# Router logits given columns of another PSUM bank, with the attention and router steps of TensorE and ScalarE reordered to match

A Trainium2 kernel in raw Bass, reviewed for correctness before it was run.

## The reference

~~~python
import numpy as np
import jax
import jax.numpy as jnp
def _softmax(x, axis=-1):
    return jax.nn.softmax(x, axis=axis)
def _gelu(x):
    return jax.nn.gelu(x, approximate=True)
def _silu(x):
    return jax.nn.silu(x)
def _sigmoid(x):
    return jax.nn.sigmoid(x)
def _layernorm(x, axis=-1, eps=1e-05):
    m = jnp.mean(x, axis=axis, keepdims=True)
    v = jnp.var(x, axis=axis, keepdims=True)
    return (x - m) / jnp.sqrt(v + eps)
def _scatter_add(tgt, idx, src, axis=0):
    return tgt.at[idx].add(src)
def _segment_sum(src, seg, n):
    return jax.ops.segment_sum(src, seg, n)
kernel_name = 'mk_flamingo_gated_d1_seqx_r4_52eeda'
def setup_inputs(seed: int=0):
    np.random.seed(seed)
    _w = jnp.asarray
    def _rec_inputs():
        import jax
        import jax.numpy as jnp
        _rk = jax.random.key(seed)
        x = -0.0003929 + 0.9999 * jax.random.normal(jax.random.fold_in(_rk, 1), (16, 256, 256), jnp.float32)
        _lenS = 256 - jax.random.randint(jax.random.fold_in(_rk, 7), (16,), 0, max(1, 256 // 4) + 1, jnp.int32)
        _lenS2 = 256 - jax.random.randint(jax.random.fold_in(_rk, 8), (16,), 0, max(1, 256 // 4) + 1, jnp.int32)
        _ctx_768P = jax.random.normal(jax.random.fold_in(_rk, 11), (16, 16, 192), jnp.float32)
        _ctx_768c = jax.random.dirichlet(jax.random.fold_in(_rk, 511), 0.3 * jnp.ones((16,), jnp.float32), (16, 256))
        _ctx_768t = jnp.einsum('bsk,bkd->bsd', _ctx_768c, _ctx_768P)
        _ctx_768t = _ctx_768t * jax.lax.rsqrt(jnp.mean(jnp.square(_ctx_768t)) + 1e-12) * 0.953939
        ctx_768 = -7.36909e-05 + 0.999899 * (_ctx_768t + 0.3 * jax.random.normal(jax.random.fold_in(_rk, 611), (16, 256, 192), jnp.float32))
        _g = jax.random.normal(jax.random.fold_in(_rk, 9001), (2, 1), jnp.float32)
        _g = jnp.sign(_g) * jnp.maximum(jnp.abs(_g), 1.0) + (_g == 0) * 1.0
        g_xattn = _g[0]
        g_ffn = _g[1]
        return (x, ctx_768, g_xattn, g_ffn)
    x, ctx_768, g_xattn, g_ffn = _rec_inputs()
    def _L0_xattn_setup():
        import jax, jax.numpy as jnp
        import numpy as np
        EPS = 1e-08
        key = jax.random.key(seed)
        kv, kt, k1, k2, k3, k4 = jax.random.split(key, 6)
        B, S = (16, 256)
        VD, TD, H = (256, 192, 128)
        visual_features = jax.random.normal(kv, (B, S, VD), dtype=jnp.float32)
        text_features = jax.random.normal(kt, (B, S, TD), dtype=jnp.float32)
        Wv = jax.random.normal(k1, (H, VD), dtype=jnp.float32) * (1.0 / np.sqrt(VD))
        bv = jax.random.normal(k2, (H,), dtype=jnp.float32) * 0.01
        Wt = jax.random.normal(k3, (H, TD), dtype=jnp.float32) * (1.0 / np.sqrt(TD))
        bt = jax.random.normal(k4, (H,), dtype=jnp.float32) * 0.01
        return {'visual_features': visual_features, 'text_features': text_features, 'Wv': Wv, 'bv': bv, 'Wt': Wt, 'bt': bt}
    _L0_xattn_all = _L0_xattn_setup()
    _L0_xattn_in = {k: v for k, v in _L0_xattn_all.items() if k in ('Wv', 'bv', 'Wt', 'bt')}
    del _L0_xattn_all
    def _L0_ffn_setup():
        import jax, jax.numpy as jnp
        import numpy as np
        B, S, D = (4, 1024, 256)
        H = 1024
        RH = 256
        E = 16
        K = 2
        NS = 1
        def _swiglu(x, w1, w2, w3):
            return jax.nn.silu(x @ w1) * (x @ w2) @ w3
        key = jax.random.key(seed)
        ks = jax.random.split(key, 9)
        s = 0.02
        return {'x': jax.random.normal(ks[0], (B, S, D), dtype=jnp.float32), 'router_w': jax.random.normal(ks[1], (D, E), dtype=jnp.float32) * s, 'expert_bias': jnp.zeros((E,), dtype=jnp.float32), 'shared_w1': jax.random.normal(ks[2], (NS, D, H), dtype=jnp.float32) * s, 'shared_w2': jax.random.normal(ks[3], (NS, D, H), dtype=jnp.float32) * s, 'shared_w3': jax.random.normal(ks[4], (NS, H, D), dtype=jnp.float32) * s, 'routed_w1': jax.random.normal(ks[5], (E, D, RH), dtype=jnp.float32) * s, 'routed_w2': jax.random.normal(ks[6], (E, D, RH), dtype=jnp.float32) * s, 'routed_w3': jax.random.normal(ks[7], (E, RH, D), dtype=jnp.float32) * s}
    _L0_ffn_all = _L0_ffn_setup()
    _L0_ffn_in = {k: v for k, v in _L0_ffn_all.items() if k in ('router_w', 'expert_bias', 'shared_w1', 'shared_w2', 'shared_w3', 'routed_w1', 'routed_w2', 'routed_w3')}
    del _L0_ffn_all
    return {'x': x, 'ctx_768': ctx_768, 'g_xattn': g_xattn, 'g_ffn': g_ffn, 'L0_xattn_Wv': _L0_xattn_in['Wv'], 'L0_xattn_bv': _L0_xattn_in['bv'], 'L0_xattn_Wt': _L0_xattn_in['Wt'], 'L0_xattn_bt': _L0_xattn_in['bt'], 'L0_ffn_router_w': _L0_ffn_in['router_w'], 'L0_ffn_expert_bias': _L0_ffn_in['expert_bias'], 'L0_ffn_shared_w1': _L0_ffn_in['shared_w1'], 'L0_ffn_shared_w2': _L0_ffn_in['shared_w2'], 'L0_ffn_shared_w3': _L0_ffn_in['shared_w3'], 'L0_ffn_routed_w1': _L0_ffn_in['routed_w1'], 'L0_ffn_routed_w2': _L0_ffn_in['routed_w2'], 'L0_ffn_routed_w3': _L0_ffn_in['routed_w3']}
def reference(x, ctx_768, g_xattn, g_ffn, L0_xattn_Wv, L0_xattn_bv, L0_xattn_Wt, L0_xattn_bt, L0_ffn_router_w, L0_ffn_expert_bias, L0_ffn_shared_w1, L0_ffn_shared_w2, L0_ffn_shared_w3, L0_ffn_routed_w1, L0_ffn_routed_w2, L0_ffn_routed_w3):
    import jax
    import jax.numpy as jnp
    def _L0_xattn_ref(visual_features, text_features, Wv, bv, Wt, bt):
        import jax, jax.numpy as jnp
        import numpy as np
        EPS = 1e-08
        v = jnp.einsum('bsd,hd->bsh', visual_features, Wv) + bv
        t = jnp.einsum('bsd,hd->bsh', text_features, Wt) + bt
        dots = jnp.einsum('bih,bjh->bij', v, t)
        vn = jnp.linalg.norm(v, axis=-1)
        tn = jnp.linalg.norm(t, axis=-1)
        denom = jnp.maximum(vn[:, :, None] * tn[:, None, :], EPS)
        return dots / denom
    def _L0_ffn_ref(x, router_w, expert_bias, shared_w1, shared_w2, shared_w3, routed_w1, routed_w2, routed_w3):
        import jax, jax.numpy as jnp
        import numpy as np
        B, S, D = (4, 1024, 256)
        H = 1024
        RH = 256
        E = 16
        K = 2
        NS = 1
        def _swiglu(x, w1, w2, w3):
            return jax.nn.silu(x @ w1) * (x @ w2) @ w3
        shared_out = jnp.sum(jax.vmap(lambda w1, w2, w3: _swiglu(x, w1, w2, w3))(shared_w1, shared_w2, shared_w3), axis=0)
        scores = jax.nn.sigmoid(x @ router_w)
        sel_scores = scores + expert_bias
        _, top_idx = jax.lax.top_k(sel_scores, K)
        top_scores = jnp.take_along_axis(scores, top_idx, axis=-1)
        gates = jnp.sum(jax.nn.one_hot(top_idx, E, dtype=scores.dtype) * top_scores[..., None], axis=-2)
        xf = x.reshape(-1, D)
        gf = gates.reshape(-1, E).T
        def body(acc, ws):
            w1, w2, w3, g = ws
            return (acc + _swiglu(xf, w1, w2, w3) * g[:, None], None)
        routed_out, _ = jax.lax.scan(body, jnp.zeros_like(xf), (routed_w1, routed_w2, routed_w3, gf))
        return shared_out + routed_out.reshape(x.shape)
    x = x + jnp.tanh(g_xattn[0]) * _L0_xattn_ref(_layernorm(x, axis=-1), ctx_768, L0_xattn_Wv, L0_xattn_bv, L0_xattn_Wt, L0_xattn_bt)
    x = x + jnp.tanh(g_ffn[0]) * _L0_ffn_ref(_layernorm(x, axis=-1), L0_ffn_router_w, L0_ffn_expert_bias, L0_ffn_shared_w1, L0_ffn_shared_w2, L0_ffn_shared_w3, L0_ffn_routed_w1, L0_ffn_routed_w2, L0_ffn_routed_w3)
    return x
_drawn_inputs = setup_inputs
def setup_inputs(seed=0):
    import zlib
    import numpy as np
    out = dict(_drawn_inputs(seed))
    spreads = {'L0_ffn_expert_bias': (0.0, 0.548)}
    factors = {'L0_xattn_bv': 8.0,
     'L0_xattn_bt': 45.38,
     'L0_ffn_router_w': 6.001,
     'L0_ffn_routed_w1': 4.494,
     'L0_ffn_routed_w2': 4.444,
     'L0_ffn_routed_w3': 4.441,
     'L0_ffn_shared_w1': 3.619,
     'L0_ffn_shared_w2': 3.582,
     'L0_ffn_shared_w3': 3.586}
    for name, (base, spread) in spreads.items():
        noise = np.random.default_rng([zlib.crc32(name.encode()), seed]).standard_normal(out[name].shape)
        drawn = base * np.exp(spread * noise) if base else spread * noise
        out[name] = jnp.asarray(drawn.astype(out[name].dtype))
    for name, factor in factors.items():
        out[name] = (out[name] * factor).astype(out[name].dtype)
    return out
~~~

## The kernel before

This version passed the check below.

Parts that the change does not touch are left out, as marked.

~~~python
import concourse.bass as bass
from concourse import mybir
from contextlib import ExitStack
P = 128
def flamingo_block(nc, x, x_t, ctx_t, g_xattn, g_ffn, wv_t, bv, wt_t, bt, router_w, expert_bias,
                   shared_w1, shared_w2, shared_w3, routed_w1, routed_w2, routed_w3, out):
    F32, F16, I32, U32 = mybir.dt.float32, mybir.dt.float16, mybir.dt.int32, mybir.dt.uint32
    ALU = mybir.AluOpType
    ACT = mybir.ActivationFunctionType
    AX = mybir.AxisListType
    ds = bass.ds
    B, S, D = x.shape
    TOK = B * S
    NT = TOK // P
    CW = 512
    TPC = CW // P
    NC = TOK // CW
    KD = D // P
    TD = ctx_t.shape[0]
    KT = TD // 2
    H = wv_t.shape[1]
    E = router_w.shape[1]
    SH = shared_w1.shape[2]
    J = SH // P
    RH = routed_w1.shape[2]
    PARTS = 2
    PR = P // PARTS
    NRUN = -(-((2 * TOK + E * (PR - 1)) // PR) // PARTS)
    NRUN += NRUN % 2
    NBLK = -(-NRUN // 8) * 8
    NW = NBLK // 4
    WE = 2 * KD * RH + (RH // P) * D
    WH = WE // 2
    W3E = 2 * KD * RH
    WSH = 2 * KD * SH + J * D
    W3S = 2 * KD * SH
    WSCALE = 64.0
    LN_EPS = 1e-5
    INV_EPS = 1e8
    TINY = 1e-30
    x_tiles = x.rearrange("b s d -> (b s) d").rearrange("(t p) d -> p t d", p=P)
    out_tiles = out.rearrange("b s d -> (b s) d").rearrange("(t p) d -> p t d", p=P)
    xrow = nc.dram_tensor("xrow", (TOK, D), F32, kind="Internal").ap()
    xtd = nc.dram_tensor("xtd", (NC * P, 2 * KD * CW), F16, kind="Internal").ap()
    slot_token = nc.dram_tensor("slot_token", (P * NBLK, 1), I32, kind="Internal").ap()
    yrow = nc.dram_tensor("yrow", (NRUN * P, D), F32, kind="Internal").ap()
    xrow_tiles = xrow.rearrange("(t p) d -> p t d", p=P)
    ctx = ExitStack()
    with ctx:
        def sb(name, shape, dt):
            return ctx.enter_context(nc.sbuf_tensor(name, shape, dt))
        def sem(name):
            return ctx.enter_context(nc.semaphore(name))
        X = sb("X", [P, NT, D], F32)
        WR = sb("WR", [P, E * 2 * WE], F16)
        WS = sb("WS", [P, 2, WSH], F16)
        XTC = sb("XTC", [P, 2, 2, KD, CW], F16)
        GS = sb("GS", [P, 2, 2, CW], F16)
        SIL = sb("SIL", [P, 2, CW], F32)
        G = sb("G", [P, 2, CW], F32)
        STAGE = sb("STAGE", [P, 2, WE], F32)
        ROWS = sb("ROWS", [P, 8, D], F32)
        XG = ROWS[:, 0:4, :]
        YS = ROWS[:, 4:8, :]
        YG = ROWS[:, :, :].rearrange("p (t k) d -> p t k d", k=2)
        XTB = sb("XTB", [P, 4, 2, KD, P], F16)
        GT = sb("GT", [P, 2, 2, RH // P, P], F16)
# ... lines 68 to 74 left out
        LTS = sb("LTS", [P, P], F32)
# ... lines 76 to 116 left out
        SHST = arena([WSH])
        TT = arena([TOK])
        SQT = arena([2, CW])
        XT01 = arena([2 * KD, CW])
        VT = arena([CW])
        SQV = arena([CW])
        M = arena([TPC, D])
        SLOT = 2 * WE
        arena_at[0] = E * SLOT - 2 * 2 * TOK
        CTX_FROM = -(-arena_at[0] // SLOT)
        CTX = arena([2, TOK])
        rows_f = ROWS[:, :, :].rearrange("p a b -> p (a b)").rearrange("p (s k n) -> p s k n", s=2, k=KD)
        XT = [XT01[:, 0:KD, :], XT01[:, KD:2 * KD, :], rows_f[:, 0], rows_f[:, 1], SIL[:, :, :], G[:, :, :]]
        SDROW = GS[:, :, :, :].rearrange("p a b n -> p (a b n)").bitcast(F32)
        BVR = GT[:, :, :, :, :].rearrange("p a b k n -> p (a b k n)").bitcast(F32)[:, 0:H]
# ... lines 132 to 135 left out
        XHL = stage_f[:, TPC * D + KD * CW:TPC * D + 2 * KD * CW].bitcast(F16)\
# ... lines 137 to 141 left out
        SCS = arena([NT, E])
        SEL = arena([NT, E])
        EQ = arena([NT, E])
        RE = arena([NT, E])
        OH0 = arena([NT, E])
        OH1 = arena([NT, E])
        OHS = arena([NT, E])
        INCA = arena([NT // 2 + NT, E])
        INCB = arena([NT // 2 + NT, E])
        PA = arena([NT, E])
        PB = arena([NT, E])
        UNDER = -(-arena_at[0] // SLOT)
# ... lines 154 to 156 left out
        CUT_ORDER = [(e - 1, raw_slot(e)) for e in range(CTX_FROM, E)] + [(E - 1, STAGE[:, 0, :])]
        EARLY = len(CUT_ORDER) - 1
        CUT_ORDER += [(e - 1, raw_slot(e)) for e in range(UNDER + 1, CTX_FROM - 1)] + [(CTX_FROM - 2, STAGE[:, 1, :])]
        LATE = len(CUT_ORDER)
        CUT_ORDER += [(e - 1, raw_slot(e)) for e in range(1, UNDER)] + [(UNDER - 1, STAGE[:, 0, :])]
        assert sorted(e for e, _ in CUT_ORDER) == list(range(E))
        OH = [OH0, OH1]
# ... lines 164 to 177 left out
        bank = [ctx.enter_context(nc.psum_tensor(f"bank{i}", [P, CW], F32)) for i in range(8)]
        HIDDEN = ((bank[2], bank[5]), (bank[0], bank[1]))
        SHARED_ROWS = (bank[3], bank[4])
        XB = (bank[2], bank[5])
        GB = (bank[3], bank[6])
        YB = (bank[4], bank[7])
        GATED = ((GS[:, 0, 0, :], GS[:, 0, 1, :]), (GS[:, 1, 0, :], GS[:, 1, 1, :]),
# ... lines 185 to 228 left out
        added = sem("added")
        cos_done = sem("cos_done")
        s2 = sem("s2")
        s2_aggr = sem("s2_aggr")
# ... lines 233 to 242 left out
        lt_mm = sem("lt_mm")
        lt_out = sem("lt_out")
        st_rows = sem("st_rows")
        st_xt = sem("st_xt")
# ... lines 247 to 262 left out
        s_glo0 = sem("s_glo0")
        s_base = sem("s_base")
        products = sem("products")
        bef_ready = sem("bef_ready")
        word_mm = sem("word_mm")
        ld_raw = [sem(f"ld_raw{i}") for i in range(E)]
        w_hi = sem("w_hi")
        w_lo = sem("w_lo")
        odd_w12 = sem("odd_w12")
        odd_w3 = sem("odd_w3")
        xg = [sem(f"xg{i}") for i in range(4)]
        b_tx = sem("b_tx")
        b_xhi = sem("b_xhi")
        b_xlo = sem("b_xlo")
        b_h = sem("b_h")
        b_sil = sem("b_sil")
        b_g = sem("b_g")
        b_tg = sem("b_tg")
        b_ghi = sem("b_ghi")
        b_glo = sem("b_glo")
        b_y = sem("b_y")
        b_yev = sem("b_yev")
        st_y = [sem(f"st_y{i}") for i in range(4)]
        yg = [sem(f"yg{i}") for i in range(4)]
        cmb = sem("cmb")
        st_out = sem("st_out")
        NSMALL = 3 * 16
        CTX_PARTS = (0, CW, 2 * CW, 4 * CW, 6 * CW, 8 * CW)
        WP = WSH // NC
        LAST = NC - 1
        HW = CW // 2
        NORM_TILES = ((0, NT // 4), (NT // 4, NT))
        FILL = 8
        NCA = NC // 2
        NSA = NCA * J
        POOL_FROM, POOL_TO = 2, J + 1
        def blocks_in_slot(u):
            return (NRUN - u + 3) // 4
        EX = 4
        NSE = NSA + EX
        def based(c):
            return c + 1 if c < NCA else c + 2
        CUTS = [0] * (J + 5) + [2, 1] * 10 + [1] * 2 + [0]
        assert len(CUTS) == NSE and sum(CUTS) == 2 * E
        FIRST, LEFT = NSE + 4, NC * J - 1 - (NSE + 4)
        TILES = {FIRST + q: (q + 1) * NT // LEFT - q * NT // LEFT for q in range(LEFT)}
        assert sum(TILES.values()) == NT
        def odd_half(w, b):
            e = (w >> (4 * (b % 4 + 2))) & (E - 1)
            return WR[:, :].rearrange("p (e h n) -> p e h n", e=E, h=2)[:, ds(e, 1), :, :]\
                .rearrange("p a h n -> p (a h) n")
        block = ctx.enter_context(nc.Block())
        @block.sync
        def _(sp):
            sp.dma_start(wt[:, :, :], wt_t.rearrange("(k p) h -> p k h", p=KT)).then_inc(ld_text, 16)
            sp.dma_start(btc[:, :], bt.rearrange("(p o) -> p o", o=1)).then_inc(ld_text, 16)
            xt_k = x_t.rearrange("(k p) n -> p k n", p=P)
            def load_xt(c):
                sp.dma_start(XT[c % 6], xt_k[:, :, c * CW:(c + 1) * CW]).then_inc(ld_xt[c], 16)
            ctx_k = ctx_t.rearrange("(k p) n -> p k n", p=KT)
            def load_ctx(i):
                part = slice(CTX_PARTS[i], CTX_PARTS[i + 1])
                sp.dma_start(CTX[0:KT, :, part], ctx_k[:, :, part]).then_inc(ld_ctx[i], 16)
            def load_x(i):
                sp.dma_start(X[:, i * (NT // 4):(i + 1) * (NT // 4), :],
                             x_tiles[:, i * (NT // 4):(i + 1) * (NT // 4), :]).then_inc(ld_x[i], 16)
            load_ctx(0)
# ... lines 330 to 410 left out
        def _(pool):
# ... lines 412 to 439 left out
            def add_attention(c):
                for u in range(2):
                    pool.wait_ge(cos_done, c * 2 + (u + 1))
                    xs = X[:, ds(c * TPC + 2 * u, 2), :]
                    pool.tensor_tensor(xs, xs, M[:, 2 * u:2 * u + 2, :], ALU.add).then_inc(added, 1)
# ... lines 445 to 463 left out
            def scatter(t):
                u = t // 4 % 2
                if t >= 8 and t % 4 == 0:
                    pool.wait_ge(scat[u], t // 8 * (8 * 16))
                for k in range(2):
                    pool.indirect_dma_start(out=slot_token, in_=tokid[:, t:t + 1], in_offset=None,
                                            out_offset=bass.IndirectOffsetOnAxis(
                                                ap=sloti[:, k, t:t + 1].bitcast(U32), axis=0))\
# ... lines 472 to 479 left out
            def fetch(b):
                u = b % 4
                if b >= 4:
                    pool.wait_ge(b_tx, b - 3)
                pool.indirect_dma_start(out=XG[:, u, :], out_offset=None, in_=xrow,
                                        in_offset=bass.IndirectOffsetOnAxis(
                                            ap=idx[:, b:b + 1].bitcast(U32), axis=0)).then_inc(xg[u], 16)
# ... lines 487 to 491 left out
            def bring(t):
# ... lines 493 to 495 left out
                for k in range(2):
                    pool.indirect_dma_start(out=YG[:, u, k, :], out_offset=None, in_=yrow,
                                            in_offset=bass.IndirectOffsetOnAxis(
                                                ap=posi[:, k, t:t + 1].bitcast(U32), axis=0))\
# ... lines 500 to 503 left out
        def _(act):
# ... lines 505 to 527 left out
            def deviation_rows(i):
# ... lines 529 to 531 left out
                last.then_inc(sdrow_ready, 1)
            def lead_v(c, first=False):
                act.wait_ge(v_mm, c + 1)
                if not first:
                    act.wait_ge(n_mm, c)
                act.activation(SQV, bank[5][:, :], ACT.Square).then_inc(v_sqr, 1)
                if not first:
                    act.wait_ge(dot, c * 2)
                act.activation(VT, bank[5][:, :], ACT.Copy, scale=tg[:, 0:1]).then_inc(v_sq, 1)
            def lead_norm(c, first=False):
                act.wait_ge(n_mm, c + 1)
                if not first:
                    act.wait_ge(rv_ready, c)
                act.activation(vn[:, :], bank[2][:, 0:TPC], ACT.Sqrt).then_inc(vn_sq, 1)
            def scales(c, first=False):
                act.wait_ge(rv_ready, c + 1)
                act.wait_ge(rb, c + 1)
                for u in range(2):
                    if not first:
                        act.wait_ge(added, c * 2 + (u - 1))
                    for i in range(2):
                        last = act.activation(M[:, 2 * u + i, :], bank[6][:, u * D:(u + 1) * D], ACT.Copy,
                                              scale=rv[:, 2 * u + i:2 * u + i + 1])
                    last.then_inc(m_ready, 1)
            def lag(c, first=False):
                for u in range(2):
                    act.wait_ge(t2, c * 2 + (u + 1))
                    if u == 0 and not first:
                        act.wait_ge(lt_mm, c)
                        act.wait_ge(hl2, c)
# ... lines 562 to 564 left out
                    act.activation(XHL[:, 0, :, u * D:(u + 1) * D], half, ACT.Copy).then_inc(x2t, 1)
            def logits(c, at, first=False):
                act.wait_ge(lt_mm, c + 1)
                if not first:
                    act.wait_ge(r_mm, c)
                act.activation(LTS[:, :], at, ACT.Copy).then_inc(lt_out, 1)
            def weights_hi(c):
                act.activation(WS[:, 0, ds(c * WP, WP)], SHST[:, ds(c * WP, WP)], ACT.Copy, scale=WSCALE)\
                    .then_inc(ws_hi, 1)
            def deviation(c):
                act.wait_ge(ve2_ready, c + 1)
                act.activation(sd2[:, :], ve2[:, :], ACT.Sqrt).then_inc(sd2_ready, 1)
            text(0)
            text(1)
            text(2)
            text(3)
            deviation1(0)
            text(4)
            text(5)
            act.wait_ge(sdrow_zero, 1)
            deviation_rows(0)
            text(6)
            lead_v(0, True)
            text(7)
            act.wait_ge(t_norm, NC)
            act.activation(tn[:, :], bank[2][:, 0:NT], ACT.Sqrt).then_inc(t_sqrt, 1)
            lead_norm(0, True)
            scales(0, True)
            deviation1(1)
            lead_v(1)
            deviation_rows(1)
            lead_norm(1)
            deviation(0)
            scales(1)
            lag(0, True)
            act.wait_ge(ld_shared, 48)
            weights_hi(0)
            weights_hi(1)
            lead_v(2)
            logits(0, bank[1][:, 0:P], True)
            lead_norm(2)
            deviation(1)
            weights_hi(2)
            with act.Fori(2, LAST) as c:
                scales(c)
                lag(c - 1)
                lead_v(c + 1)
                logits(c - 1, bank[1][:, 0:P])
                lead_norm(c + 1)
                deviation(c)
                weights_hi(c + 1)
            scales(LAST)
            lag(LAST - 1)
            def silu(n, j, first=False):
                a = j % 2
                act.wait_ge(s_h, n + 1)
                if not first:
                    act.wait_ge(s_g, n - 1)
                act.activation(SIL[:, a, :], HIDDEN[a][0][:, :], ACT.Silu, scale=1.0 / WSCALE).then_inc(s_sil, 1)
            def hidden_hi(n, j):
                a = j % 2
                act.wait_ge(s_g, n + 1)
                if n >= 3:
                    act.wait_ge(s_y, n - 2)
                act.activation(GATED[n % 3][0], G[:, a, :], ACT.Copy).then_inc(s_ghi, 1)
            def routed_hi(m, h):
                e, raw = CUT_ORDER[m]
                if h == 0:
                    act.wait_ge(ld_raw[m], 48)
                    if m >= 1:
                        act.wait_ge(w_lo, 2 * m - 1)
                act.activation(WR[:, e * SLOT + h * WH:e * SLOT + (h + 1) * WH], raw[:, h * WH:(h + 1) * WH],
                               ACT.Copy, scale=WSCALE).then_inc(w_hi, 1)
            act.preload_act_table(ACT.Silu)
            silu(0, 0, True)
            act.preload_act_table(ACT.Sqrt)
            deviation(LAST)
            act.preload_act_table(ACT.Silu)
            logits(LAST - 1, bank[6][:, 0:P])
            silu(1, 1, True)
            hidden_hi(0, 0)
            hidden_hi(1, 1)
            lag(LAST)
            silu(2, 2)
            logits(LAST, bank[6][:, P:2 * P])
            hidden_hi(2, 2)
            silu(3, 3)
# ... lines 652 to 669 left out
            def x_hi(b):
# ... lines 671 to 673 left out
                act.activation(XTB[:, b % 4, 0], XB[b % 2][:, 0:KD * P].rearrange("p (k n) -> p k n", k=KD), ACT.Copy)\
                    .then_inc(b_xhi, 1)
            def r_silu(b, u, first=False):
                act.wait_ge(b_h, b + 1)
                if not first:
                    act.wait_ge(b_g, b - 1)
                act.activation(SIL[:, u, 0:RH], bank[u][:, 0:RH], ACT.Silu, scale=1.0 / WSCALE).then_inc(b_sil, 1)
            def g_hi(b, u, first=False):
                act.wait_ge(b_tg, b + 1)
                if not first:
                    act.wait_ge(b_y, b - 1)
                act.activation(GT[:, u, 0], GB[u][:, 0:RH].rearrange("p (k n) -> p k n", k=RH // P), ACT.Copy)\
                    .then_inc(b_ghi, 1)
            def odd_second(b, w, first=False):
                if not first:
                    act.wait_ge(b_y, b - 1)
                act.activation(W3[:, b % 2], odd_half(w, b)[:, :, W3E:WE], ACT.Copy).then_inc(odd_w3, 1)
# ... lines 691 to 726 left out
        def _(dve):
# ... lines 728 to 737 left out
            def variances(i):
                tiles = slice(*NORM_TILES[i])
                dve.tensor_tensor(gsum[:, tiles], st[:, tiles, 1], st[:, tiles, 4], ALU.subtract)
                link1(dve.tensor_tensor(var1[:, tiles], st[:, tiles, 2], st[:, tiles, 5], ALU.add))
                dve.tensor_scalar(gsum[:, tiles], gsum[:, tiles], 0.5, None, ALU.mult)
                link1(dve.tensor_scalar(var1[:, tiles], var1[:, tiles], 1.0 / D, LN_EPS, ALU.mult, ALU.add))
                link1(dve.tensor_tensor(rstd1[:, tiles], gsum[:, tiles], gsum[:, tiles], ALU.mult))
                dve.tensor_tensor(var1[:, tiles], var1[:, tiles], rstd1[:, tiles], ALU.add).then_inc(ve1_ready, 1)
            def inverse_deviations(i):
                tiles = slice(*NORM_TILES[i])
                dve.wait_ge(sd1_ready, i + 1)
                link1(dve.reciprocal(rstd1[:, tiles], tmp1[:, tiles]))
                dve.tensor_scalar(clip1[:, tiles], rstd1[:, tiles], INV_EPS, None, ALU.mult).then_inc(clip1_ready, 1)
            def inverse_norm(c, first=False):
                dve.wait_ge(vn_sq, c + 1)
                if not first:
                    dve.wait_ge(m_ready, c * 2)
                dve.tensor_scalar(vn[:, :], vn[:, :], TINY, None, ALU.max).then_inc(rv_own, 1)
                dve.wait_ge(rv_own, c + 1)
                dve.reciprocal(rv[:, :], vn[:, :]).then_inc(rv_ready, 1)
            def attend(c):
                for u in range(2):
                    dve.wait_ge(dot, c * 2 + (u + 1))
                    dve.wait_ge(m_ready, c * 2 + (u + 1))
                    for i in range(2):
                        last = dve.scalar_tensor_tensor(out=M[:, 2 * u + i, :], in0=M[:, 2 * u + i, :],
                                                        scalar=clip1[:, ds(c * TPC + (2 * u + i), 1)],
                                                        in1=bank[u][:, i * D:(i + 1) * D],
                                                        op0=ALU.min, op1=ALU.mult)
                    last.then_inc(cos_done, 1)
            def statistics2(c):
                for u in range(2):
# ... lines 770 to 775 left out
            def deviations2(c):
# ... lines 777 to 781 left out
                dve.wait_ge(s2_aggr, c + 1)
                dve.tensor_scalar(ve2[:, :], mv2[:, :, 1], LN_EPS, None, ALU.add).then_inc(ve2_ready, 1)
            def normalise2(c, first=False):
                dve.wait_ge(sd2_ready, c + 1)
                dve.reciprocal(rs2[:, :], sd2[:, :]).then_inc(s2_rs, 1)
                dve.wait_ge(s2_rs, c + 1)
                if not first:
                    dve.wait_ge(t2, c * 2)
                    dve.wait_ge(st_rows, c * 16)
# ... lines 791 to 802 left out
            dve.wait_ge(tanh_done, 1)
            dve.tensor_scalar(tgs[:, :], tg[:, 1:2], 1.0 / WSCALE, None, ALU.mult).then_inc(tgs_done, 1)
            dve.wait_ge(cs_mm, 1)
            for k in range(KD):
# ... lines 807 to 814 left out
            dve.wait_ge(t_sqrt, 1)
            link1(dve.tensor_scalar(tn[:, :], tn[:, :], TINY, None, ALU.max))
            dve.reciprocal(rt[:, :], tn[:, :]).then_inc(rt_ready, 1)
            inverse_norm(0, True)
# ... lines 819 to 850 left out
            PADT = NT // 2
            PADE = E // 2
# ... lines 853 to 915 left out
            def block_experts(ends):
# ... lines 917 to 919 left out
                link(dve.tensor_reduce(bef[:, :], ended[:, :, :], AX.X, ALU.add))
                dve.tensor_scalar(bef[:, :], bef[:, :], float(E - 1), None, ALU.min).then_inc(bef_ready, 1)
            def block_words():
                dve.wait_ge(word_mm, 1)
                dve.tensor_copy(blk_word[:, :], bank[6][0:1, 0:PARTS * NW]).then_inc(routed_ok, 1)
            def add_shared(c, combined=None, steps=J):
                dve.wait_ge(s_y, c * J + steps)
                if combined is not None:
                    dve.wait_ge(cmb, combined)
                for k in range(TPC):
# ... lines 930 to 933 left out
            def add_routed(t, slot, count, chunks):
# ... lines 935 to 937 left out
                for k in range(2):
                    if k == 1:
                        dve.wait_ge(cmb, t * 2 + 1)
                    dve.scalar_tensor_tensor(out=xs, in0=YG[:, slot, k, :], scalar=gate[:, k, ds(t, 1)],
                                             in1=xs, op0=ALU.mult, op1=ALU.add).then_inc(cmb, 1)
            def gate_hidden(n, j, first=False, pool=None):
                a = j % 2
                dve.wait_ge(s_sil, n + 1)
                if not first:
                    dve.wait_ge(s_ghi, n - 1)
                if pool is not None:
                    dve.wait_ge(s_glo0, pool)
                elif not first:
                    dve.wait_ge(s_glo, n - 1 if n - 2 < POOL_FROM else n - 1 - (POOL_TO - POOL_FROM))
                dve.scalar_tensor_tensor(out=G[:, a, :], in0=HIDDEN[a][1][:, :], scalar=1.0 / WSCALE,
# ... lines 953 to 958 left out
            def routed_lo(m, h):
                e, raw = CUT_ORDER[m]
                at = e * SLOT + h * WH
                dve.wait_ge(w_hi, m * 2 + (h + 1))
                if m >= 1 and h == 0:
                    dve.wait_ge(w_lo, 2 * m)
                dve.scalar_tensor_tensor(out=WR[:, at + WE:at + WE + WH], in0=raw[:, h * WH:(h + 1) * WH],
# ... lines 966 to 1023 left out
            def x_lo(b):
                dve.wait_ge(b_xhi, b + 1)
                dve.tensor_tensor(XTB[:, b % 4, 1], XB[b % 2][:, 0:KD * P].rearrange("p (k n) -> p k n", k=KD),
                                  XTB[:, b % 4, 0], ALU.subtract).then_inc(b_xlo, 1)
            def gated(b, u, first=False):
                dve.wait_ge(b_sil, b + 1)
                if not first:
                    dve.wait_ge(b_tg, b - 1)
                dve.scalar_tensor_tensor(out=G[:, u, 0:RH], in0=bank[u][:, RH:2 * RH], scalar=1.0 / WSCALE,
# ... lines 1033 to 1037 left out
            def rows(b):
# ... lines 1039 to 1042 left out
                dve.tensor_copy(YS[:, u, :], YB[b % 2][:, 0:D]).then_inc(b_yev, 1)
            def odd_first(b, w, first=False):
                if not first:
                    dve.wait_ge(b_h, b - 1)
                dve.tensor_copy(W12[:, b % 2], odd_half(w, b)[:, :, 0:W3E]).then_inc(odd_w12, 1)
# ... lines 1048 to 1109 left out
        def _(pe):
# ... lines 1111 to 1137 left out
            def deviation_rows(i):
# ... lines 1139 to 1141 left out
                                        tmp1[:, c * TPC:(c + 1) * TPC], ident[:, :])
                last.then_inc(sd_t, 1)
            def values(c, first=False):
                pe.wait_ge(ld_xt[c], 16)
                if first:
                    pe.wait_ge(wv_ready, 1)
                    pe.wait_ge(bv4_ready, 1)
                else:
                    pe.wait_ge(v_sq, c)
                for k in range(KD):
                    pe.matmul(bank[5][:, :], wv[:, k, :], XT[c % 6][:, k, :], start=(k == 0), stop=False,
                              skip_group_check=True)
                pe.wait_ge(sdrow_ready, 1 if c < 2 else 2)
                for i in range(TPC):
                    last = pe.matmul(bank[5][:, i * P:(i + 1) * P], BV4[:, i, :], SDROW[:, c * P:(c + 1) * P],
                                     start=False, stop=(i == TPC - 1), skip_group_check=True)
                last.then_inc(v_mm, 1)
            def row_norms(c, first=False):
                if first:
                    pe.wait_ge(rt_ready, 1)
                else:
                    pe.wait_ge(m_ready, c * 2)
                for i in range(TPC):
                    last = pe.matmul(bank[6][:, i * P:(i + 1) * P], rt[:, ds(c * TPC + i, 1)].to_broadcast([P, P]),
                                     ident[:, :], start=True, stop=True)
                last.then_inc(rb, 1)
            def v_norms(c, first=False):
                pe.wait_ge(v_sqr, c + 1)
                pe.wait_ge(t_sqrt, 1) if first else pe.wait_ge(vn_sq, c)
                for k in range(TPC):
                    last = pe.matmul(bank[2][:, k:k + 1], SQV[:, k * P:(k + 1) * P], ones[:, 0:1],
                                     start=True, stop=True)
                last.then_inc(n_mm, 1)
            def dots(c, first=False, logits=None):
                pe.wait_ge(v_sq, c + 1)
                for u in range(2):
                    if not first:
                        pe.wait_ge(cos_done, c * 2 + (u - 1))
                    if u == 1 and logits is not None:
                        pe.wait_ge(lt_out, logits + 1)
                    for i in range(2):
                        last = pe.matmul(bank[u][:, i * D:(i + 1) * D], VT[:, (2 * u + i) * P:(2 * u + i + 1) * P],
                                         TT[:, ds(c * CW + u * S, S)], start=True, stop=True)
                    last.then_inc(dot, 1)
            def transpose2(c):
                pe.wait_ge(xl2, c + 1)
                for u in range(2):
                    if c == 0:
                        pe.wait_ge(sdrow_ready, 2)
                    else:
                        pe.wait_ge(x2t, c * 2 + (u - 1))
                    for k in range(KD):
                        for i in range(2):
                            last = pe.transpose(bank[3 + u][:, k * D + i * P:k * D + (i + 1) * P],
                                                XL2[:, 2 * u + i, k * P:(k + 1) * P], ident[:, :])
                    last.then_inc(t2, 1)
            def router(c, at):
                pe.wait_ge(x2f, c * 2 + 2)
                for k in range(KD):
                    for i in range(TPC):
                        last = pe.matmul(at[32 * i:32 * i + 32, :], rw[:, k, :], X2T[:, k, i * P:(i + 1) * P],
                                         start=(k == 0), stop=(k == KD - 1), tile_position=(0, 32 * i))
                last.then_inc(lt_mm, 1)
            def router_rows(c):
                pe.wait_ge(lt_out, c + 1)
                pe.matmul(bank[7][:, ds(c * (TPC * E), TPC * E)], LTS[:, :],
                          ident[:, :].rearrange("p (i s) -> p i s", s=32)[:, :, 0:E],
                          start=True, stop=True).then_inc(r_mm, 1)
            text(0)
            text(1)
            pe.wait_ge(ld_small, NSMALL)
            column_sums()
            text(2)
            text(3)
            text(4)
            text(5)
            deviation_rows(0)
            text(6)
            values(0, True)
            text(7)
            t_norms(LAST)
            dots(0, True)
            v_norms(0, True)
            row_norms(0, True)
            values(1)
            deviation_rows(1)
            row_norms(1)
            v_norms(1)
            dots(1)
            values(2)
            transpose2(0)
            pe.wait_ge(cos_done, 4)
            router(0, bank[1][:, 0:P])
            row_norms(2)
            v_norms(2)
            for c in range(2, LAST):
                router_rows(c - 2)
                dots(c, logits=c - 2)
                transpose2(c - 1)
                values(c + 1)
                pe.wait_ge(cos_done, c * 2 + 2)
                router(c - 1, bank[1][:, 0:P])
                row_norms(c + 1)
                v_norms(c + 1)
            dots(LAST, logits=LAST - 2)
            router_rows(LAST - 2)
            transpose2(LAST - 1)
            def ranks():
                pe.wait_ge(ohs_ready, 1)
                pe.matmul(bank[6][:, :], before[:, :], OHS.rearrange("p a b -> p (a b)"), start=True, stop=True)\
                    .then_inc(rank, 1)
                pe.wait_ge(sig, 1)
                pe.matmul(bank[7][:, :], ones[:, :], OHS.rearrange("p a b -> p (a b)"), start=True, stop=True)\
                    .then_inc(rank, 1)
            def words():
                pe.wait_ge(bef_ready, 1)
                for s in range(PARTS):
                    last = pe.matmul(bank[6][0:1, s * NW:(s + 1) * NW], bef[0:NBLK, s:s + 1], pack[0:NBLK, :],
                                     start=True, stop=True)
                last.then_inc(word_mm, 1)
            def hidden(n, u, j, first=False, load=None, products=(0, 1)):
                a = j % 2
                if load is not None:
                    pe.wait_ge(ld_xtc[u], load)
                if not first:
                    pe.wait_ge(s_g, n - 1)
                for w in products:
                    acc = HIDDEN[a][w]
                    for k in range(KD):
                        at = (w * KD + k) * SH + j * P
                        for m, (wx, xx) in enumerate(((0, 0), (0, 1), (1, 0))):
                            last = pe.matmul(acc[:, :], WS[:, wx, at:at + P], XTC[:, u, xx, k, :],
                                             start=(k == 0 and m == 0), stop=(k == KD - 1 and m == 2))
                if 1 in products:
                    last.then_inc(s_h, 1)
            def shared_rows(n, j, evacuated=None, half=None):
                a = j % 2
                if isinstance(n, int) and POOL_FROM <= n < POOL_TO:
                    pe.wait_ge(s_glo0, n + 1 - POOL_FROM)
                elif isinstance(n, int) and n < POOL_FROM:
                    pe.wait_ge(s_glo, n + 1)
                else:
                    pe.wait_ge(s_glo, n + (1 - (POOL_TO - POOL_FROM) + (half or 0)))
                if evacuated is not None:
                    pe.wait_ge(s_base, evacuated)
                at = W3S + j * D
                for i in range(TPC) if half is None else (2 * half, 2 * half + 1):
                    acc = SHARED_ROWS[i // 2][:, (i % 2) * D:(i % 2 + 1) * D]
                    for m, (gx, wx) in enumerate(((0, 0), (0, 1), (1, 0))):
                        last = pe.matmul(acc, GATED[n % 3][gx][:, i * P:(i + 1) * P], WS[:, wx, at:at + D],
                                         start=(n in (NSE, n - j) and m == 0 and i % 2 == 0),
                                         stop=((j == J - 1 or n == NSE - 1) and m == 2),
                                         skip_group_check=True)
                last.then_inc(s_y, 1)
            def late_rows(n):
                shared_rows(n, n % J, based(n // J - 1) if n % J == 0 and n > 0 else None)
            def steps(start, end, with_routing=False):
                for n in range(start, end):
                    c, j = n // J, n % J
                    hidden(n, c % 2, j, load=(c // 2 * 16 + 16) if j == 0 else None)
                    late_rows(n - 2)
                    if with_routing and n == 7:
                        ranks()
                    if with_routing and n == 13:
                        words()
            pe.wait_ge(ws_lo, NC)
# ... lines 1308 to 1310 left out
            pe.wait_ge(m_ready, 2 * NC)
            router(LAST - 1, bank[6][:, 0:P])
            pe.wait_ge(cos_done, 2 * NC)
            hidden(1, 0, 1, first=True)
            hidden(2, 0, 2)
            router_rows(LAST - 1)
            transpose2(LAST)
            hidden(3, 0, 3)
            router(LAST, bank[6][:, P:2 * P])
            pe.wait_ge(x2t, 2 * NC)
            late_rows(0)
# ... lines 1322 to 1325 left out
            LAST_WORD = (NRUN - 1) // 4 * 4 - 2
# ... lines 1327 to 1340 left out
            def block_hidden(b, e):
# ... lines 1342 to 1346 left out
                for k in range(KD):
# ... lines 1348 to 1350 left out
                    for m, (xx, w) in enumerate(((0, hi), (0, lo), (1, hi))):
                        for s in range(PARTS):
                            part = slice(s * PR, (s + 1) * PR)
                            last = pe.matmul(bank[u][part, :], XTB[:, b % 4, xx, k, part], w[s],
                                             start=(k == 0 and m == 0), stop=(k == KD - 1 and m == 2),
                                             tile_position=(0, s * PR))
                last.then_inc(b_h, 1)
# ... lines 1358 to 1364 left out
            def block_rows(b, e):
# ... lines 1366 to 1370 left out
                for k in range(RH // P):
# ... lines 1372 to 1374 left out
                    for m, (gx, w) in enumerate(((0, hi), (0, lo), (1, hi))):
                        for s in range(PARTS):
                            part = slice(s * PR, (s + 1) * PR)
                            last = pe.matmul(YB[u][part, 0:D], GT[:, u, gx, k, part], w[s],
                                             start=(k == 0 and m == 0), stop=(k == RH // P - 1 and m == 2),
                                             tile_position=(0, s * PR))
                last.then_inc(b_y, 1)
# ... lines 1382 to 1413 left out
_INS = ["x", "x_t", "ctx_t", "g_xattn", "g_ffn", "wv_t", "bv", "wt_t", "bt", "router_w", "expert_bias",
        "shared_w1", "shared_w2", "shared_w3", "routed_w1", "routed_w2", "routed_w3"]
def kernel(x, ctx_768, g_xattn, g_ffn, L0_xattn_Wv, L0_xattn_bv, L0_xattn_Wt, L0_xattn_bt, L0_ffn_router_w,
# ... lines 1417 to 1423 left out
    given = [x, x.reshape(-1, x.shape[-1]).T, ctx_768.transpose(2, 0, 1).reshape(ctx_768.shape[2], -1), g_xattn, g_ffn,
             np.asarray(L0_xattn_Wv).T, L0_xattn_bv, np.asarray(L0_xattn_Wt).T, L0_xattn_bt,
             L0_ffn_router_w, L0_ffn_expert_bias, L0_ffn_shared_w1, L0_ffn_shared_w2, L0_ffn_shared_w3,
             L0_ffn_routed_w1, L0_ffn_routed_w2, L0_ffn_routed_w3]
    nc = bacc.Bacc("TRN2", target_bir_lowering=False, num_devices=1)
    arrays, args = {}, []
    for name, a in zip(_INS, given):
        a = np.ascontiguousarray(a)
        arrays[f"in_{name}"] = a
        args.append(nc.dram_tensor(f"in_{name}", a.shape, mybir.dt.from_np(a.dtype), kind="ExternalInput").ap())
    args.append(nc.dram_tensor("out", tuple(x.shape), mybir.dt.float32, kind="ExternalOutput").ap())
# ... lines 1435 to 1438 left out
~~~

## The change

The router's transposed logits used to borrow the first 128 columns of `bank[1]`, which tied them to the attention products. They now go to `ROUTED = bank[2][:, P:2 * P]`, beside the four row-norm columns, so `dots` and `router` no longer wait on each other's bank. TensorE can then issue the next chunk's products, values and norms ahead of the router. ScalarE evacuates the next `v` before the lagging transposes and takes the norm before the logits.

~~~diff
--- before.py
+++ after.py
@@ -292,8 +292,9 @@
         LAST = NC - 1
         HW = CW // 2
         NORM_TILES = ((0, NT // 4), (NT // 4, NT))
         FILL = 8
+        ROUTED = bank[2][:, P:2 * P]
         NCA = NC // 2
         NSA = NCA * J
         POOL_FROM, POOL_TO = 2, J + 1
         def blocks_in_slot(u):
@@ -595,23 +596,23 @@
             deviation_rows(1)
             lead_norm(1)
             deviation(0)
             scales(1)
+            lead_v(2)
             lag(0, True)
+            lead_norm(2)
+            logits(0, ROUTED, True)
             act.wait_ge(ld_shared, 48)
             weights_hi(0)
             weights_hi(1)
-            lead_v(2)
-            logits(0, bank[1][:, 0:P], True)
-            lead_norm(2)
             deviation(1)
             weights_hi(2)
             with act.Fori(2, LAST) as c:
                 scales(c)
+                lead_v(c + 1)
                 lag(c - 1)
-                lead_v(c + 1)
-                logits(c - 1, bank[1][:, 0:P])
                 lead_norm(c + 1)
+                logits(c - 1, ROUTED)
                 deviation(c)
                 weights_hi(c + 1)
             scales(LAST)
             lag(LAST - 1)
@@ -1171,15 +1172,13 @@
                 for k in range(TPC):
                     last = pe.matmul(bank[2][:, k:k + 1], SQV[:, k * P:(k + 1) * P], ones[:, 0:1],
                                      start=True, stop=True)
                 last.then_inc(n_mm, 1)
-            def dots(c, first=False, logits=None):
+            def dots(c, first=False):
                 pe.wait_ge(v_sq, c + 1)
                 for u in range(2):
                     if not first:
                         pe.wait_ge(cos_done, c * 2 + (u - 1))
-                    if u == 1 and logits is not None:
-                        pe.wait_ge(lt_out, logits + 1)
                     for i in range(2):
                         last = pe.matmul(bank[u][:, i * D:(i + 1) * D], VT[:, (2 * u + i) * P:(2 * u + i + 1) * P],
                                          TT[:, ds(c * CW + u * S, S)], start=True, stop=True)
                     last.then_inc(dot, 1)
@@ -1196,8 +1195,10 @@
                                                 XL2[:, 2 * u + i, k * P:(k + 1) * P], ident[:, :])
                     last.then_inc(t2, 1)
             def router(c, at):
                 pe.wait_ge(x2f, c * 2 + 2)
+                if not isinstance(c, int) or 0 < c < LAST - 1:
+                    pe.wait_ge(lt_out, c)
                 for k in range(KD):
                     for i in range(TPC):
                         last = pe.matmul(at[32 * i:32 * i + 32, :], rw[:, k, :], X2T[:, k, i * P:(i + 1) * P],
                                          start=(k == 0), stop=(k == KD - 1), tile_position=(0, 32 * i))
@@ -1229,22 +1230,20 @@
             v_norms(1)
             dots(1)
             values(2)
             transpose2(0)
-            pe.wait_ge(cos_done, 4)
-            router(0, bank[1][:, 0:P])
             row_norms(2)
             v_norms(2)
+            router(0, ROUTED)
             for c in range(2, LAST):
+                dots(c)
+                values(c + 1)
                 router_rows(c - 2)
-                dots(c, logits=c - 2)
                 transpose2(c - 1)
-                values(c + 1)
-                pe.wait_ge(cos_done, c * 2 + 2)
-                router(c - 1, bank[1][:, 0:P])
                 row_norms(c + 1)
                 v_norms(c + 1)
-            dots(LAST, logits=LAST - 2)
+                router(c - 1, ROUTED)
+            dots(LAST)
             router_rows(LAST - 2)
             transpose2(LAST - 1)
             def ranks():
                 pe.wait_ge(ohs_ready, 1)
~~~

## The check

The check is the build for the chip, then a run in the instruction-level simulator with its race detector on. The run must end, and the outputs must be finite and agree with the reference within bounds. The ways it can end:

A. it passes
B. a data race: two accesses to the same memory (SBUF, PSUM or DRAM) that nothing orders, a PSUM bank conflict among them
C. a semaphore race: a wait that different increments can meet, or an increment or clear that is not ordered with a wait and can change what the wait sees
D. deadlock or hang: instructions wait on each other for ever, whether the build finds the cycle, the simulator stops, or the run times out
E. NaN or inf turns up in an output or on the way
F. wrong values: finite, but they differ from the reference by more than the check allows
G. a read of memory that was never written or still holds another tile's data, or an access out of bounds
H. the build refuses the kernel: no space, an operand or instruction that the hardware rules do not allow, or a check of the builder such as low-precision accumulation
I. the chip stops the program with an error

## The review, before the run

With TOK = 4096, NC = 8 and LAST = 7. The TensorE loop and the ScalarE `Fori` both run c = 2..6. ROUTED carries `router(0)` to `router(5)`; chunks 6 and 7 still use `bank[6]`.

**`bank[2]`, least trusted.** In the loop it now has two TensorE writers: `v_norms` into columns 0..3 and `router` into columns 128..255. In the loop it has two ScalarE readers: `lead_norm` through `bank[2][:, 0:TPC]`, and `logits`. All of them cover all four quadrants.

The pairs that are ordered:
- `router(c-1)` after the `logits(c-2)` read: the new `pe.wait_ge(lt_out, c)` gives it.
- `v_norms(c+2)` after the `logits(c-1)` read: `v_norms` waits `v_sqr >= c+3`. That comes from `lead_v(c+2)`, which follows `logits(c-1)` on ScalarE.
- `v_norms(c+1)` after the `lead_norm(c)` read: `pe.wait_ge(vn_sq, c)`.
- The first `hidden` on `bank[2]` after the last reads: `router_rows(5)` waits `lt_out >= 6`, and `lead_norm(7)` precedes `logits(5)` on ScalarE.

The remaining pair is `router(c-1)` writing against `lead_norm(c+1)` reading.
- TensorE runs `v_norms(c + 1)`, then `router(c - 1, ROUTED)`. ScalarE runs `lag(c - 1)`, `lead_norm(c + 1)`, `logits(c - 1, ROUTED)`.
- `lead_norm(c+1)` waits `n_mm >= c+2`, which `v_norms(c+1)` posts before the router starts. It does not wait for the router.
- `router(c-1)` waits `x2f >= 2c` and `lt_out >= c-1`. `x2f` appears to be raised by the X2T copy in the elided lines of `lag`, ahead of `lead_norm`. Nothing in `router` waits `vn_sq >= c+2`.

First instance, in the prologue: `router(0, ROUTED)` starts once `x2f` is 2, with no `lt_out` wait. ScalarE then still has the last XHL copy of `lag(0)` and `lead_norm(2)` to run. That copy is 512 elements, roughly half a microsecond. `router(0)` is eight matmuls of 128 columns, so the norm read probably falls inside the router's writes. The same pair returns on all five loop trips.

The columns are disjoint, so no value is overwritten. However, the Trainium skill's PSUM page says that a TensorE write and a ScalarE read of one bank and quadrant collide even on disjoint columns. It asks for ordering by bank and quadrant, not by address. The old code kept the router in `bank[1]` behind `cos_done`, and the norms alone in `bank[2]`. The missing order is a wait for `vn_sq >= c+2` before `router(c-1)`.

**Accumulation bits.** Each `v_norms` matmul has `start=True` and clears bits across the bank. The router's k = 0 and k = 1 passes are contiguous on TensorE, and its four outputs lie in separate quadrants. Cleared bits leave finished logits intact. Safe.

**`bank[0]`, `bank[1]`.** Only `dots` writes them and `attend` reads them in this phase, held by `cos_done`. Dropping the `lt_out` wait and the extra `cos_done` waits is sound, and `cos_done >= 2 * NC` still precedes `hidden(1, ...)`.

**X2T and LTS.** `lag(c)` waits `lt_mm >= c`, and `logits(c)` waits `r_mm >= c`. Both are unchanged and satisfiable.

**Deadlock.**
- `lead_v(c+1)`, now ahead of `lag(c-1)`, needs `dots(c)`, `values(c+1)` and `v_norms(c)`. All precede `transpose2(c-1)` on TensorE, and none needs `lag(c-1)`.
- `row_norms(c+1)` needs `scales(c)`, which is earlier on ScalarE.
- `router_rows(c-2)` needs `logits(c-2)` from the previous trip.
- `lead_norm(c+1)` still follows `lag(c-1)`, so VectorE faces no new cycle.

**Counts.** `lt_mm`, `lt_out` and `r_mm` still rise once per chunk. The router wait applies for c = 1..5 only, and `router(6)` uses `bank[6]` behind `m_ready`.

**Shapes and numerics.** ROUTED is 128 columns, like the old slice. The arithmetic is unchanged, and every column read has been written.

The residual chance of passing is that the detector compares bytes rather than banks.

A 0.14, B 0.79, C 0.01, D 0.03, E 0.00, F 0.01, G 0.01, H 0.01, I 0.00

Forecast: B.

## The result

The version failed with a data race.

~~~text
PsumBankConflict: PSUM bank conflict (core 0): PE WRITE(bank2) and the earlier Activation READ(bank2) both use PSUM bank 2, partitions 0-31, and nothing orders them: the earlier instruction is Activation instruction #51 and engine PE is only synchronized with Activation instructions through #49. Two engines may not access one 2048-byte PSUM bank within the same 32-partition quadrant at the same time, reads included and whether or not their bytes overlap (here partitions 0-127 on Activation and 0-31 on PE): the bank is one single-ported RAM per partition and the hardware does not arbitrate. On trn2 the NEFF runs to completion and NRT reports TRAINIUM_NC_ERROR_TYPE_PSUM_COLLISION (NRT_EXEC_COMPLETED_WITH_ERR, code 1004), a colliding read can return corrupted data and a colliding Activation or DVE write is mostly dropped; measured for every pairing of a PE write, an Activation read or write and a DVE read or write in one block, clean across quadrants and across banks. Order the two with a semaphore wait, or put them on different banks. (neuron-cc's scheduler fences such pairs, in a pass concourse does not run; Tile serializes the accesses to each PSUM bank.)
Prior Instruction I-1204 : ACT Activation wait:S[rv_ready]>=2 out=[dt.float32@vn_set:[[4, 128], [1, 4]]] in=[dt.float32@bank2_set:[[512, 128], [1, 4]], 0, 1, 0] func=ActivationFunctionType.Sqrt  update:S[vn_sq]++1
Current Instruction I-6333 :  PE Matmult wait:S[x2f]>=2 out=[dt.float32@bank2_set+128:[[512, 32], [1, 128]]] in=[dt.float32@STAGE_set+1024:[[3072, 128], [1, 128]], dt.float32@rw_set:[[64, 128], [1, 32]]] start_tensor_calc=True stop_tensor_calc=False tile_size=(128, 32) tile_position=(0, 0) 
~~~

## The repair

A later version passed the same check. Against the failing version:

~~~diff
--- before.py
+++ after.py
@@ -288,18 +288,19 @@
         st_out = sem("st_out")
         NSMALL = 3 * 16
         CTX_PARTS = (0, CW, 2 * CW, 4 * CW, 6 * CW, 8 * CW)
         WP = WSH // NC
         LAST = NC - 1
         HW = CW // 2
         NORM_TILES = ((0, NT // 4), (NT // 4, NT))
         FILL = 8
         ROUTED = bank[2][:, P:2 * P]
+        VNORMS = bank[7][:, LAST * (TPC * E):LAST * (TPC * E) + TPC]
         NCA = NC // 2
         NSA = NCA * J
         POOL_FROM, POOL_TO = 2, J + 1
         def blocks_in_slot(u):
             return (NRUN - u + 3) // 4
         EX = 4
         NSE = NSA + EX
         def based(c):
             return c + 1 if c < NCA else c + 2
@@ -537,19 +538,19 @@
                     act.wait_ge(n_mm, c)
                 act.activation(SQV, bank[5][:, :], ACT.Square).then_inc(v_sqr, 1)
                 if not first:
                     act.wait_ge(dot, c * 2)
                 act.activation(VT, bank[5][:, :], ACT.Copy, scale=tg[:, 0:1]).then_inc(v_sq, 1)
             def lead_norm(c, first=False):
                 act.wait_ge(n_mm, c + 1)
                 if not first:
                     act.wait_ge(rv_ready, c)
-                act.activation(vn[:, :], bank[2][:, 0:TPC], ACT.Sqrt).then_inc(vn_sq, 1)
+                act.activation(vn[:, :], VNORMS, ACT.Sqrt).then_inc(vn_sq, 1)
             def scales(c, first=False):
                 act.wait_ge(rv_ready, c + 1)
                 act.wait_ge(rb, c + 1)
                 for u in range(2):
                     if not first:
                         act.wait_ge(added, c * 2 + (u - 1))
                     for i in range(2):
                         last = act.activation(M[:, 2 * u + i, :], bank[6][:, u * D:(u + 1) * D], ACT.Copy,
                                               scale=rv[:, 2 * u + i:2 * u + i + 1])
@@ -1164,19 +1165,19 @@
                     pe.wait_ge(m_ready, c * 2)
                 for i in range(TPC):
                     last = pe.matmul(bank[6][:, i * P:(i + 1) * P], rt[:, ds(c * TPC + i, 1)].to_broadcast([P, P]),
                                      ident[:, :], start=True, stop=True)
                 last.then_inc(rb, 1)
             def v_norms(c, first=False):
                 pe.wait_ge(v_sqr, c + 1)
                 pe.wait_ge(t_sqrt, 1) if first else pe.wait_ge(vn_sq, c)
                 for k in range(TPC):
-                    last = pe.matmul(bank[2][:, k:k + 1], SQV[:, k * P:(k + 1) * P], ones[:, 0:1],
+                    last = pe.matmul(VNORMS[:, k:k + 1], SQV[:, k * P:(k + 1) * P], ones[:, 0:1],
                                      start=True, stop=True)
                 last.then_inc(n_mm, 1)
             def dots(c, first=False):
                 pe.wait_ge(v_sq, c + 1)
                 for u in range(2):
                     if not first:
                         pe.wait_ge(cos_done, c * 2 + (u - 1))
                     for i in range(2):
                         last = pe.matmul(bank[u][:, i * D:(i + 1) * D], VT[:, (2 * u + i) * P:(2 * u + i + 1) * P],
@@ -1231,24 +1232,26 @@
             dots(1)
             values(2)
             transpose2(0)
             row_norms(2)
             v_norms(2)
             router(0, ROUTED)
             for c in range(2, LAST):
                 dots(c)
                 values(c + 1)
+                pe.wait_ge(vn_sq, c + 1)
                 router_rows(c - 2)
                 transpose2(c - 1)
                 row_norms(c + 1)
                 v_norms(c + 1)
                 router(c - 1, ROUTED)
             dots(LAST)
+            pe.wait_ge(vn_sq, NC)
             router_rows(LAST - 2)
             transpose2(LAST - 1)
             def ranks():
                 pe.wait_ge(ohs_ready, 1)
                 pe.matmul(bank[6][:, :], before[:, :], OHS.rearrange("p a b -> p (a b)"), start=True, stop=True)\
                     .then_inc(rank, 1)
                 pe.wait_ge(sig, 1)
                 pe.matmul(bank[7][:, :], ones[:, :], OHS.rearrange("p a b -> p (a b)"), start=True, stop=True)\
                     .then_inc(rank, 1)
~~~

## Which parts matter

Each of these was run through the same check:

- the repair without its part at lines 1240 to 1240 (from `router_rows(c - 2)`) of the failing version: passed the check
- the repair without its part at lines 1246 to 1246 (from `router_rows(LAST - 2)`) of the failing version: passed the check
- the repair without its part at lines 1173 to 1173 (from `last = pe.matmul(bank[2][:, k:k + 1], SQV[:, k * P:(k + 1) * P], ones[`) of the failing version: read memory that it had not written, or went out of bounds ("RuntimeError: Attempt to read data for psum tensor bank7 (id: 8) accessed memory that's uninitialized")
- only the part of the repair at lines 297 to 297 (from `NCA = NC // 2`) of the failing version: failed with a data race, as before
- only the part of the repair at lines 1240 to 1240 (from `router_rows(c - 2)`) of the failing version: failed with a data race, as before
- only the part of the repair at lines 1246 to 1246 (from `router_rows(LAST - 2)`) of the failing version: failed with a data race, as before

## Why

The change put the router's output into a bank that already held another live result. `ROUTED = bank[2][:, P:2 * P]` shares `bank[2]` with the four norm columns. `v_norms` writes those as `bank[2][:, k:k + 1]`, and `lead_norm` reads them as `bank[2][:, 0:TPC]`. The columns are disjoint, but the rule is one engine at a time per bank and quadrant.

The tool's pair can be identified from its waits.

- The prior instruction is a Sqrt of four bank 2 columns into `vn`, waiting `S[rv_ready]>=2`. `lead_norm(c)` waits `act.wait_ge(rv_ready, c)`, so this is `lead_norm(2)` in the prologue.
- The current instruction is a matmul to `bank2_set+128` waiting `S[x2f]>=2`, with tile position (0, 0). `router(c, at)` waits `pe.wait_ge(x2f, c * 2 + 2)`, so this is `router(0, ROUTED)`, at its first matmul.

In code order, TensorE runs `v_norms(2)` and then `router(0, ROUTED)`. ScalarE runs `lag(0, True)`, `lead_norm(2)` and then `logits(0, ROUTED, True)`.

`lead_norm(2)` waits for `v_norms(2)` through `n_mm`, so those two are ordered. `router(0)` has no `lt_out` wait, because the new condition starts at c = 1. It waits only for `x2f`. The last `vn_sq` wait ahead of it is `v_norms(2)` waiting `vn_sq` 2, which covers `lead_norm(1)`.

The message says PE is synchronised with Activation through #49, while the read is #51. That fits `x2f` coming from the last X2T copy of `lag(0)` as #49, with the XHL copy as #50. The X2T line is left out, so this numbering is inferred.

In the loop, `router(c - 1, ROUTED)` adds only `lt_out >= c-1`, which covers `logits(c-2)` and, before it on ScalarE, `lead_norm(c)`. The read by `lead_norm(c+1)` is again uncovered. The tool reported only the prologue pair, so the loop trips rest on the code alone.

**The repair.** The cure is the move of the norms to `VNORMS = bank[7][:, LAST * (TPC * E):LAST * (TPC * E) + TPC]`, columns 448 to 451, made in the definition, the write and the read together. After it the router and the norms share no bank, so the pair is gone and not merely hidden.

- Without the write's part, `lead_norm` reads `bank[7]` columns nobody wrote, and the run fails on uninitialised memory.
- The definition alone leaves the race as before.
- Leaving out only the read's part was not run.

The two added waits, `pe.wait_ge(vn_sq, c + 1)` and `pe.wait_ge(vn_sq, NC)`, are not what removes it. Each alone leaves the race, and the repair passes when one of the two is left out, whichever it is. They guard `router_rows`, which also writes `bank[7]`.

That order already exists. `router_rows(c - 2)` waits `lt_out >= c-1`, set by `logits(c-2)`, which follows `lead_norm(c)` on ScalarE. For `router_rows(LAST - 2)`, `lt_out >= 6` comes from `logits(5)`, which follows `lead_norm(7)`. Removing both waits at once was not run.

The new norm columns are also the first columns of chunk 7's rows. Any `router_rows(LAST)`, whose call is not among the printed lines, would wait `lt_out >= 8`, long after `lead_norm(7)`.

A smaller cure would keep `bank[2]` and make `router(c)` for ROUTED wait `vn_sq >= c + 3`, which is 3 for `router(0)`. The printed lines show no cycle from it, but it was not run and would hold the router behind the norm read.

## On a chip

It can do harm on a chip. The Trainium skill's page "PSUM — Partial Sum Buffer" measured a TensorE write against a ScalarE read of one bank and quadrant as a `PSUM_COLLISION` (status 1004) whose reads mostly return wrong data, disjoint columns included, and here the damaged read would feed `vn` and the attention scale. Whether the two accesses overlap in time on hardware is not shown.

## The review in hindsight

The forecast and the cause were both right. The deciding step was listing the readers and writers of `bank[2]` in the loop by engine and finding one pair left: "Nothing in `router` waits `vn_sq >= c+2`." It also picked the prologue pair of `router(0, ROUTED)` and `lead_norm(2)`, with the XHL copy in between, and the tool's wait values and its #49 and #51 agree.

One claim went further than the evidence: "the norm read probably falls inside the router's writes". The tool reports the read as the earlier access and objects to the missing order, not to a measured overlap. The argument did not need that timing.

The review named the missing order as a wait on `vn_sq`; the repair that was run moved the norms to another bank instead.

## What to carry to other kernels

When a result is moved into spare columns of a PSUM bank, list every other reader and writer of that whole bank and quadrant, and find a wait for each pair on different engines. Disjoint columns order nothing. Check which instruction raises the semaphore waited on: a wait on one ScalarE result does not cover a read that ScalarE issues later. When a wait is added as a guard, see whether an existing wait already implies it through the order in which one compute engine completes its instructions; an increment on a nop does not by itself give that order.
